# A change to a kernel

A Trainium2 kernel in raw Bass. Each change is traced through the code before it is run; then its result is given, and at the end why.

## The inputs

The reference program's inputs, by name, type and shape:

~~~text
x: float32 [3125, 256]
src: int32 [100000]
dst: int32 [100000]
node_type_24: int32 [3125]
L0_gnn_emb: float32 [24, 256]
L0_gnn_le_W1: float32 [1024, 512]
L0_gnn_le_b1: float32 [1024]
L0_gnn_ln_g: float32 [1024]
L0_gnn_ln_b: float32 [1024]
L0_gnn_le_W2: float32 [256, 1024]
L0_gnn_le_b2: float32 [256]
L0_gnn_W1: float32 [256, 256]
L0_gnn_al1: float32 [4, 64]
L0_gnn_ar1: float32 [4, 64]
L0_gnn_b1: float32 [256]
L0_gnn_W2: float32 [256, 256]
L0_gnn_al2: float32 [4, 64]
L0_gnn_ar2: float32 [4, 64]
L0_gnn_b2: float32 [256]
L0_ffn_gate_w: float32 [256, 8]
L0_ffn_gate_b: float32 [8]
L0_ffn_w1: float32 [8, 256, 1024]
L0_ffn_b1: float32 [8, 1024]
L0_ffn_w2: float32 [8, 1024, 256]
L0_ffn_b2: float32 [8, 256]
L1_gnn_W_w: float32 [256, 256]
L1_gnn_W_b: float32 [256]
L1_gnn_U_w: float32 [256, 256]
L1_gnn_U_b: float32 [256]
L1_gnn_V_w: float32 [256, 256]
L1_gnn_V_b: float32 [256]
L1_gnn_attn_l: float32 [256]
L1_gnn_attn_r: float32 [256]
L1_gnn_gamma: float32 [256]
L1_gnn_beta: float32 [256]
L1_ffn_W1: float32 [256, 1024]
L1_ffn_b1: float32 [1024]
L1_ffn_Wg: float32 [1024, 8]
L1_ffn_bg: float32 [8]
L1_ffn_Wd: float32 [8, 1024, 256]
L1_ffn_bd: float32 [8, 256]
~~~

## The kernel

This version passes the check below. Parts that the changes do not touch are left out, as marked.

~~~python
from contextlib import ExitStack
import numpy as np
import concourse.bass as bass
from concourse import mybir
F32 = mybir.dt.float32
BF16 = mybir.dt.bfloat16
I32 = mybir.dt.int32
U32 = mybir.dt.uint32
ALU = mybir.AluOpType
ACT = mybir.ActivationFunctionType
AX = mybir.AxisListType
ds = bass.ds
P = 128
N = 3125
D = 256
NB = -(-N // P)
# ... lines 17 to 28 left out
HW = HD + 1
# ... lines 30 to 50 left out
CW = 20
NL = 4
CK = NB * CW
SPAN = [(0, 8), (2, 12), (6, 16), (8, 20)]
FULL = ET - 1
SPAN_AT = [NB * sum(hi - lo for lo, hi in SPAN[:j]) for j in range(ET)]
# ... lines 57 to 60 left out
MT = P // H
# ... lines 62 to 70 left out
RR = 4
RING = 12
QP = 32
ST = 3 * QP
NR = -(-NB * QC * H // P)
BIG = float(2.0 ** 100)
def skewed(eng, count, unroll, front, back, peel=0):
    def step(n, k):
        front(n + 1, (k + 1) % unroll)
        back(n, k)
# ... lines 81 to 89 left out
    back(count - 1, (count - 1) % unroll)
# ... lines 91 to 120 left out
    def sem(name):
        sems.append(nc.alloc_semaphore(stage + name))
        return sems[-1]
# ... lines 124 to 231 left out
        sb, ps, sem = alloc(nc, ctx, "sort_")
# ... lines 233 to 325 left out
def stage_encode_count(nc, C, A):
    with ExitStack() as ctx:
        sb, ps, sem = alloc(nc, ctx, "encode_")
# ... lines 329 to 334 left out
        with ExitStack() as early:
# ... lines 336 to 365 left out
            with nc.Block(no_gpsimd_drain=True) as block:
# ... lines 367 to 413 left out
                def _(v):
# ... lines 415 to 425 left out
                    for j, (lo, hi_) in enumerate(SPAN):
                        nc.vector.memset(lower[:, j:j + 1], float(lo)).then_inc(s_lim, 1)
# ... lines 428 to 508 left out
                def _(act):
# ... lines 510 to 519 left out
                    for k in range(4):
                        nc.scalar.copy(flat[:, cuts[k]:cuts[k + 1]], zcol[:, 0:1].broadcast_to([P, cuts[k + 1] - cuts[k]])).then_inc(s_zero, 1)
                    act.wait_ge(s_lw, 2)
                    nc.scalar.copy(lab_w[:, :], p_u[0:ST, :, :].rearrange("p a f -> p (a f)")).then_inc(s_hi, 1)
                    for c in range(FC + 1):
                        if c == 1:
                            act.wait_ge(s_rest, 1)
                            nc.scalar.copy(lab_w[QP:2 * QP, :], part[QP:2 * QP, :]).then_inc(s_hi, 1)
                            nc.scalar.copy(lab_w[2 * QP:ST, :], part[2 * QP:ST, :]).then_inc(s_hi, 1)
                        act.wait_ge(s_p, c + 1)
                        o = w21[:, c, :] if c < FC else b21[:, :]
                        nc.scalar.copy(o, p_z[:, c % 2, 0:D + 2 * H]).then_inc(s_pc, 1)
                    ln_sqrt(nc, act, rstd, s_var, s_std)
                    act.wait_ge(s_rest, 2)
                    nc.scalar.copy(lab_w[2 * QP:ST, :], part[2 * QP:ST, :]).then_inc(s_hi, 1)
# ... lines 535 to 578 left out
        sb, ps, sem = alloc(nc, ctx, "mix_")
# ... lines 580 to 585 left out
        z = sb("z", [P, F]); zT = sb("zT", [P, FC, P]); back = sb("back", [P, P])
# ... lines 587 to 592 left out
        s_sd = sem("s_sd"); s_rs = sem("s_rs"); s_z = sem("s_z"); s_zT = sem("s_zT"); s_zTc = sem("s_zTc")
        s_f = sem("s_f"); s_row = sem("s_row"); s_rowd = sem("s_rowd")
# ... lines 595 to 598 left out
        def own(g, j):
            lo, hi = SPAN[j]
            at = SPAN_AT[j] + (lo * NB if j == FULL else 0)
            return R[g % NL][:, at:at + (hi - lo) * NB]
# ... lines 603 to 606 left out
        def to_count(g, j):
            lo, hi = (0, CW) if j == FULL else SPAN[j]
            return p_c[g % 2][:, lo * NB:hi * NB]
        def counted(g):
            return p_c[g % 2][:, 0:CK].rearrange("p (d b) -> p b d", b=NB)
        with nc.Block(no_gpsimd_drain=True) as block:
            @block.sync
            def _(sp):
                for b in range(NB):
                    sp.wait_ge(s_row, b * 2 + 2)
                    store_features(sp, C, C.tab1, b, s_rowd)
                sp.wait_ge(s_rowd, 32 * NB)
            @block.gpsimd
            def _(gp):
                nc.gpsimd.tensor_scalar(back[:, :], C.iota[:, :], -1.0, None, ALU.mult).then_inc(s_back, 1)
                gp.wait_ge(s_back, 1)
                for g in range(1, CG, 2):
# ... lines 624 to 626 left out
                    for j in range(ET):
                        nc.gpsimd.tensor_scalar(L[g % NL][:, j, :], back[:, :], lowT[:, i, j * CP + p:j * CP + p + 1], None, ALU.is_equal).then_inc(s_Lp, 1)
            @block.vector
            def _(v):
# ... lines 631 to 658 left out
                def inverse(b):
                    v.wait_ge(s_sd, b + 1)
                    nc.vector.reciprocal(rs2[:, :], sd2[:, :]).then_inc(s_rs, 1)
                    v.wait_ge(s_rs, b + 1)
                    nc.vector.scalar_tensor_tensor(out=off2[:, :], in0=mv2[:, 0:1], scalar=-1.0, in1=rs2[:, :], op0=ALU.mult, op1=ALU.mult).then_inc(s_off2, 1)
                def features(b):
                    v.wait_ge(s_f, b + 1)
                    nc.vector.tensor_tensor(feat[:, b, :, 0:HD], p_f[:, 0:D].rearrange("p (h d) -> p h d", h=H), b21[:, 0:D].rearrange("p (h d) -> p h d", h=H), ALU.add).then_inc(s_row, 1)
                    nc.vector.tensor_tensor(C.ler[:, b * 2 * H:(b + 1) * 2 * H], p_f[:, D:D + 2 * H], b21[:, D:D + 2 * H], ALU.add).then_inc(s_row, 1)
# ... lines 668 to 696 left out
            def _(act):
# ... lines 698 to 720 left out
                def copy_x(b):
# ... lines 722 to 724 left out
                    nc.scalar.copy(xT[b % 2][:, :], p_x[:, 0:KC * P]).then_inc(s_xTc, 1)
                    nc.scalar.copy(ohT[b % 2][:, :], p_x[0:ST, KC * P:KC * P + P]).then_inc(s_xTc, 1)
# ... lines 727 to 763 left out
            def _(pe):
# ... lines 765 to 798 left out
                def second(b):
                    pe.wait_ge(s_zTc, b * FC + FC)
                    if b >= 1:
                        pe.wait_ge(s_row, b * 2)
# ... lines 803 to 829 left out
def stage_scores(nc, C, layer):
    with ExitStack() as ctx:
        sb, ps, sem = alloc(nc, ctx, f"scores{layer}_")
# ... lines 833 to 840 left out
        with nc.Block(no_gpsimd_drain=True) as block:
# ... lines 842 to 884 left out
            def _(act):
# ... lines 886 to 891 left out
                nc.scalar.copy(riseT[:, :], p_r[0:NB * H, 0:P]).then_inc(s_rc, 1)
# ... lines 893 to 900 left out
def stage_attend_dense(nc, C, layer):
    with ExitStack() as ctx:
        sb, ps, sem = alloc(nc, ctx, f"dense{layer}_")
# ... lines 904 to 914 left out
        with nc.Block(no_gpsimd_drain=True) as block:
# ... lines 916 to 948 left out
            def _(act):
                with when_near(C, act, 1):
                    def take(c):
# ... lines 952 to 955 left out
                        for a in range(NQ):
                            nc.scalar.copy(part[:, a, 0:n], p_o[c % 2][:, a, 0:n]).then_inc(s_part, 1)
                    def keep(c):
                        for b in range(blocks(c)):
# ... lines 960 to 965 left out
                            for a in range(NQ):
                                lo, hi = a * MT, min(HW, (a + 1) * MT)
                                nc.scalar.copy(to[:, :, lo:hi], p_r[u % 2][0:rows, a, :].rearrange("p (h d) -> p h d", h=H)[:, :, MT - (hi - lo):MT]).then_inc(s_acc, 1)
# ... lines 969 to 972 left out
            def _(pe):
                with when_near(C, pe, 1):
# ... lines 975 to 984 left out
                    for c in range(NDC):
                        n = width(c)
                        for q in range(NB):
# ... lines 988 to 990 left out
                            for a in range(NQ):
                                lo = min(a * MT, HW - MT)
                                for h in range(H):
                                    if a == 0:
                                        pe.wait_ge(s_W, t * H + h + 1)
                                    m = nc.tensor.matmul(p_o[c % 2][h * MT:(h + 1) * MT, a, 0:n], feat[:, q, h, lo:lo + MT], W[t % 2][:, h, 0:n],
# ... lines 997 to 1002 left out
def stage_attend(nc, C, A, table, layer):
    with ExitStack() as ctx:
        sb, ps, sem = alloc(nc, ctx, f"attend{layer}_")
# ... lines 1006 to 1031 left out
        with nc.Block(no_gpsimd_drain=True) as block:
# ... lines 1033 to 1148 left out
            def _(act):
                with when_near(C, act, 0):
                    def front(g, k):
                        act.wait_ge(s_T, g + 1)
                        nc.scalar.copy(ohT[k % 2][:, :], p_oT[:, :]).then_inc(s_cp, 1)
                        nc.scalar.copy(elT[k % 2][:, :], p_eT[0:H, :]).then_inc(s_cp, 1)
                        nc.scalar.activation(pen[k % 2][:, :], p_oT[:, :], ACT.Copy, bias=-1.0).then_inc(s_cp, 1)
                    def back(g, k):
                        act.wait_ge(s_m, g * 4 + 4)
                        nc.scalar.activation(resc[k % 2][:, :], dm[:, :], ACT.Exp).then_inc(s_rc, 1)
                        act.wait_ge(s_sl, g * 2 + 2)
                        nc.scalar.activation(Gw[k % 2][:, :, :, HD], sl[:, :, :], ACT.Exp).then_inc(s_p, 1)
                    front(0, 0)
                    with act.Fori(0, NG // UN - 1) as i:
                        for k in range(UN):
                            g = i * UN + k
                            back(g, k)
                            front(g + 1, (k + 1) % UN)
                    for g in range(NG - UN, NG):
                        back(g, g % UN)
# ... lines 1169 to 1220 left out
def stage_between(nc, C, A):
    with ExitStack() as ctx:
        sb, ps, sem = alloc(nc, ctx, "between_")
# ... lines 1224 to 1228 left out
        p_a = ps("p_a", [P, 512]); p_t = [ps(f"p_t{k}", [P, 512]) for k in range(2)]; p_f = [ps(f"p_fb{k}", [P, 512]) for k in range(2)]
        s_w = sem("s_w"); s_wa = sem("s_wa"); s_wac = sem("s_wac"); s_den = sem("s_den"); s_h = sem("s_h")
        s_t = sem("s_t"); s_tc = sem("s_tc"); s_f = sem("s_f"); s_row = sem("s_row")
        s_rowd = sem("s_rowd")
        feat = C.feat[:, :].rearrange("p (b h d) -> p b h d", h=H, d=HW)
        with nc.Block(no_gpsimd_drain=True) as block:
            @block.sync
            def _(sp):
# ... lines 1237 to 1240 left out
                for b in range(NB):
                    sp.wait_ge(s_row, b * 2 + 2)
                    store_features(sp, C, C.tab2, b, s_rowd)
                sp.wait_ge(s_rowd, 32 * NB)
            @block.vector
            def _(v):
# ... lines 1247 to 1261 left out
                nc.vector.tensor_copy(wg[:, :, D:D + 2 * H], p_a[:, 0:KC * 2 * H].rearrange("p (c h) -> p c h", c=KC)).then_inc(s_wac, 1)
                for b in range(NB):
                    v.wait_ge(s_f, b + 1)
                    nc.vector.tensor_copy(feat[:, b, :, 0:HD], p_f[b % 2][:, 0:D].rearrange("p (h d) -> p h d", h=H)).then_inc(s_row, 1)
                    nc.vector.tensor_copy(C.ler[:, b * 2 * H:(b + 1) * 2 * H], p_f[b % 2][:, D:D + 2 * H]).then_inc(s_row, 1)
# ... lines 1267 to 1278 left out
            def _(pe):
# ... lines 1280 to 1288 left out
                project_attention_vectors(nc, p_a, wgr, alr, s_wa)
                turn(1)
                pe.wait_ge(s_wac, 1)
                for b in range(NB):
                    pe.wait_ge(s_tc, (b + 1) * KC)
                    if b >= 2:
                        pe.wait_ge(s_row, (b - 1) * 2)
# ... lines 1296 to 1300 left out
def stage_route(nc, C, A):
    with ExitStack() as ctx:
        sb, ps, sem = alloc(nc, ctx, "route_")
# ... lines 1304 to 1322 left out
        with nc.Block(no_gpsimd_drain=True) as block:
# ... lines 1324 to 1357 left out
            def _(v):
# ... lines 1359 to 1479 left out
                nc.vector.scalar_tensor_tensor(out=C.back[:, :], in0=ixf[:, :], scalar=float(CAP), in1=pos[:, :], op0=ALU.mult, op1=ALU.add).then_inc(s_v, 1)
# ... lines 1481 to 1484 left out
            def _(act):
                for b in range(NB + 1):
# ... lines 1487 to 1489 left out
                    if b >= 1:
# ... lines 1491 to 1493 left out
                        nc.scalar.copy(xT[(b - 1) % 2][:, :], p_t[(b - 1) % 2][:, 0:KC * P]).then_inc(s_tc, 1)
# ... lines 1495 to 1530 left out
def stage_experts(nc, C, A):
    with ExitStack() as ctx:
        sb, ps, sem = alloc(nc, ctx, "experts_")
# ... lines 1534 to 1559 left out
        with nc.Block(no_gpsimd_drain=True) as block:
# ... lines 1561 to 1720 left out
                    k = e % 2
                    if e == NE - 1:
                        v.wait_ge(s_ix, 16 * (QN // 2))
                        v.wait_ge(s_ixg, 16 * (QN - QN // 2))
                        nc.vector.tensor_tensor(C.dlq[:, :, 0:QR], C.ixq[:, :, :, 1], base[:, :].unsqueeze(2).broadcast_to([P, QN, QR]), ALU.subtract).then_inc(s_dl, 1)
                        v.wait_ge(s_mixed, 16 * (NB + 1))
                        by_block = base[:, :].rearrange("p (b j) -> p b j", j=H)
                        nc.vector.tensor_tensor(C.dlq[:, :, QR].rearrange("p (b j) -> p b j", j=H), C.mixed[:, 0:NB, 1:2].broadcast_to([P, NB, H]), by_block, ALU.subtract).then_inc(s_dl, 1)
                        nc.vector.tensor_tensor(C.dlq[:, :, QR + 1].rearrange("p (b j) -> p b j", j=H), C.mixed[:, NB:NB + 1, 1:2].broadcast_to([P, NB, H]), by_block, ALU.subtract).then_inc(s_dl, 1)
                    for t in range(TS):
                        n, w = e * TS + t, wide[t]
                        v.wait_ge(s_y, n + 1)
                        if t == 0 and e >= 2:
                            v.wait_ge(s_yd[k], (e - k) * 16)
                        shared(p_y[0:w, n % 2, 0:D], b2[0:w, e * D:(e + 1) * D], C.eshare[0:w, e * CS // P + t:e * CS // P + t + 1], safe[k][0:w, t, :], w)
                v.wait_ge(s_dl, 3)
            @block.scalar
            def _(act):
                for e in range(NE):
                    act.wait_ge(s_t, e + 1)
                    nc.scalar.copy(xT[:, :, :], p_t[:, :, 0:CAP]).then_inc(s_tc, 1)
                    for c in range(FC):
                        act.wait_ge(s_h, e * FC + c + 1)
                        nc.scalar.activation(hT[:, c, :], p_h[:, c % 2, 0:CAP], ACT.Relu, bias=b1[:, e, c:c + 1]).then_inc(s_hc, 1)
            @block.tensor
            def _(pe):
                def turn(e):
                    k = e % 2
                    pe.wait_ge(s_x[k], 16 * TS * (e // 2 + 1))
                    if e >= 1:
                        pe.wait_ge(s_tc, e)
                    for t in range(TS):
                        w = wide[t]
                        for c in range(KC):
                            m = nc.tensor.transpose(p_t[:, c, t * P:t * P + w], xi[k][0:w, t, c * P:c * P + P], C.ident[0:w, 0:w])
                    m.then_inc(s_t, 1)
                def hidden(e):
                    k = e % 2
                    pe.wait_ge(s_tc, e + 1)
                    if e >= 2:
                        pe.wait_ge(s_w1[k], 16 * (e // 2))
                    for c in range(FC):
                        n = e * FC + c
                        if n >= 2:
                            pe.wait_ge(s_hc, n - 1)
                        for kc in range(KC):
                            m = nc.tensor.matmul(p_h[:, c % 2, 0:CAP], w1[k][:, kc, c * P:c * P + P], xT[:, kc, :], start=(kc == 0), stop=(kc == KC - 1))
                        m.then_inc(s_h, 1)
                        if n == FC - 2:
                            pe.wait_ge(s_q, 2)
                            pe.wait_ge(s_b, QK + 6)
                            nc.tensor.matmul(p_q[:, 0:QN + 2], onesq[:, :], below[:, :], start=True, stop=True).then_inc(s_tot, 1)
                def outputs(e):
                    k = e % 2
                    pe.wait_ge(s_hc, e * FC + FC)
                    if e >= 2:
                        pe.wait_ge(s_w2[k], 16 * (e // 2))
                    for t in range(TS):
                        n, w = e * TS + t, wide[t]
                        if n >= 2:
                            pe.wait_ge(s_yc, n - 1)
                        for c in range(FC):
                            m = nc.tensor.matmul(p_y[0:w, n % 2, 0:D], hT[:, c, t * P:t * P + w], w2[k][:, c, :], start=(c == 0), stop=(c == FC - 1))
                        m.then_inc(s_y, 1)
                turn(0)
                for e in range(NE):
                    hidden(e)
                    if e + 1 < NE:
                        turn(e + 1)
                    outputs(e)
def stage_gated_in(nc, C, A):
    with ExitStack() as ctx:
        sb, ps, sem = alloc(nc, ctx, "gated_in_")
        w3 = sb("w3", [P, KC, 3 * D]); b3 = sb("b3", [1, 3 * D]); al = sb("al", [P, D]); ar = sb("ar", [P, D]); onesS = sb("onesSg", [ST, P], BF16)
        b3S = sb("b3S", [ST, 3 * D], BF16); b3m = sb("b3m", [1, 3 * D], BF16); s_bs = sem("s_bs")
        yb = [sb(f"yb{k}", [P, D]) for k in range(4)]
        st = sb("st", [P, NB * 6]); mv = sb("mv", [P, NB * 2]); rstd = sb("rstd", [P, NB])
        xn = [sb(f"xng{k}", [P, D]) for k in range(2)]; xT = [sb(f"xTg{k}", [P, KC * P]) for k in range(2)]
        row = [sb(f"rowg{k}", [P, 2 * D]) for k in range(2)]; us = [sb(f"us{k}", [P, D]) for k in range(2)]
        wf = [sb(f"wf{k}", [P, D]) for k in range(2)]
# ... lines 1801 to 1807 stand in the diff
        dlb = sb("dlb", [P, NB * QC * H], BF16); dlT = sb("dlT", [P, NR, P], BF16); p_d = ps("p_dg", [P, NR, P], BF16)
        s_db = sem("s_db"); s_dT = sem("s_dT"); s_dc = sem("s_dc"); s_dw = sem("s_dw")
        with nc.Block(no_gpsimd_drain=True) as block:
            @block.sync
            def _(sp):
                sp.dma_start(w3[:, :, :], A["w3"].rearrange("(c p) f -> p c f", p=P)).then_inc(s_w, 16)
                sp.dma_start(b3[:, :], A["b3"].rearrange("(a f) -> a f", a=1)).then_inc(s_w, 16)
                sp.dma_start(al[:, :], A["attn_l"].partition_broadcast(P)).then_inc(s_w, 16)
                sp.dma_start(ar[:, :], A["attn_r"].partition_broadcast(P)).then_inc(s_w, 16)
                sp.wait_ge(s_dc, 2)
                rest = NB * QC * H - (NR - 1) * P
# ... lines 1819 to 1825 stand in the diff
                    sp.wait_ge(s_sp, b * 5 + 5)
                    sp.dma_start(C.wr_d[:, b * P:(b + 1) * P, :].rearrange("s p d -> p s d"), wp[k][:, :, :]).then_inc(s_wd[k], 16)
                for b in range(NB + 1):
                    if b < NB:
                        back(b, b % 2)
                    if b >= 1:
                        parts(b - 1, (b - 1) % 2)
                sp.wait_ge(s_wd[0], 16 * ((NB + 1) // 2))
                sp.wait_ge(s_wd[1], 16 * (NB // 2))
                sp.wait_ge(s_dw, 32)
                sp.wait_ge(s_rowd[0], 32 * ((NB + 1) // 2))
                sp.wait_ge(s_rowd[1], 32 * (NB // 2))
# ... lines 1838 to 1844 stand in the diff
                        part = wp[k][:, s, :]
                        nc.gpsimd.tensor_copy(part, wf[k][:, :]).then_inc(s_sp, 1)
                        if s < 2:
                            hold(gp, s_sp, b * 5 + s * 2 + 1, s_spg)
                            nc.gpsimd.tensor_tensor(wf[k][:, :], wf[k][:, :], part, ALU.subtract).then_inc(s_sp, 1)
                            gp.wait_ge(s_sp, b * 5 + s * 2 + 2)
                def gather(b):
                    from_step(4, gp, s_ya, b, b - 3)
                    gp.indirect_dma_start(out=yb[b % 4][:, :], out_offset=None, in_=C.ffn_out[:, :],
                                          in_offset=bass.IndirectOffsetOnAxis(ap=C.back[:, b:b + 1], axis=0)).then_inc(s_yb[b % 4], 16)
                late = 6
                nc.gpsimd.memset(b3S[:, :], 0.0).then_inc(s_bs, 1)
                for b in range(NB + late):
                    if b == late - 2:
                        gp.wait_ge(s_w, 64)
                        gp.wait_ge(s_bs, 1)
                        nc.gpsimd.tensor_copy(b3S[0:1, :], b3[:, :]).then_inc(s_bs, 1)
                        gp.wait_ge(s_bs, 2)
                        nc.gpsimd.tensor_tensor(b3[:, :], b3[:, :], b3S[0:1, :], ALU.subtract).then_inc(s_bs, 1)
                        gp.wait_ge(s_bs, 3)
                        nc.gpsimd.tensor_copy(b3m[:, :], b3[:, :]).then_inc(s_bs, 1)
                        nc.gpsimd.tensor_copy(b3S[QP:QP + 1, :], b3[:, :]).then_inc(s_bs, 1)
                        gp.wait_ge(s_bs, 5)
                        nc.gpsimd.tensor_tensor(b3[:, :], b3[:, :], b3m[:, :], ALU.subtract).then_inc(s_bs, 1)
                        gp.wait_ge(s_bs, 6)
                        nc.gpsimd.tensor_copy(b3S[2 * QP:2 * QP + 1, :], b3[:, :]).then_inc(s_bs, 1)
                    if b < NB:
                        gather(b)
                    if b >= late:
                        split(b - late, (b - late) % 2)
            @block.vector
            def _(v):
                nc.vector.memset(onesS[:, :], 1.0).then_inc(s_one, 1)
                def add_experts(b):
                    yk = yb[b % 4]
                    x = C.X[:, b * D:b * D + D]
                    v.wait_ge(s_yb[b % 4], 16 * (b // 4 + 1))
                    nc.vector.scalar_tensor_tensor(out=x, in0=yk[:, :], scalar=C.kept[:, b:b + 1], in1=x, op0=ALU.mult, op1=ALU.add).then_inc(s_ya, 1)
                    v.wait_ge(s_ya, b + 1)
                    nc.vector.bn_stats(st[:, b * 6:b * 6 + 6], x).then_inc(s_y, 1)
                    v.wait_ge(s_y, b + 1)
                    nc.vector.bn_aggr(mv[:, b * 2:b * 2 + 2], st[:, b * 6:b * 6 + 6]).then_inc(s_st, 1)
                    v.wait_ge(s_st, b + 1)
                    nc.vector.tensor_scalar(rstd[:, b:b + 1], mv[:, b * 2 + 1:b * 2 + 2], 1e-5, None, ALU.add).then_inc(s_var, 1)
                def front(b, k):
                    v.wait_ge(s_std, b + 1)
                    nc.vector.reciprocal(rstd[:, b:b + 1], rstd[:, b:b + 1]).then_inc(s_rs, 1)
                    v.wait_ge(s_rs, b + 1)
                    from_step(2, v, s_t, b, b - 1)
                    nc.vector.tensor_scalar(xn[k][:, :], C.X[:, ds(b * D, D)], mv[:, ds(b * 2, 1)], rstd[:, ds(b, 1)],
                                            ALU.subtract, ALU.mult).then_inc(s_xn, 1)
                    v.wait_ge(s_xn, b + 1)
                    x = C.X[:, b * D:(b + 1) * D]
                    nc.vector.tensor_tensor(x, x, xn[k][:, :], ALU.add).then_inc(s_x, 1)
                def back(b, k):
                    v.wait_ge(s_a, b * 2 + 1)
                    if not isinstance(b, int) or b >= 2:
                        v.wait_ge(s_rowd[k], (b - k) * 16)
                    nc.vector.tensor_tensor(row[k][:, 0:D], p_a[k][:, 0, 0:D], al[:, :], ALU.mult).then_inc(s_row, 1)
# ... lines 1904 to 1912 stand in the diff
                    if 1 <= b <= NB:
                        front(b - 1, (b - 1) % 2)
                    if b == 1:
                        v.wait_ge(s_w, 64)
                    if b >= 3:
                        back(b - 3, (b - 3) % 2)
                v.wait_ge(s_x, NB)
            @block.scalar
            def _(act):
                nc.scalar.copy(dlb[:, :].rearrange("p (b i j) -> p b i j", i=QC, j=H), C.dlq[:, :, :].rearrange("p (b j) i -> p b i j", j=H)).then_inc(s_db, 1)
                act.wait_ge(s_dT, 1)
                nc.scalar.copy(dlT[:, 0:NR - 1, :], p_d[:, 0:NR - 1, :]).then_inc(s_dc, 1)
                rest = NB * QC * H - (NR - 1) * P
                nc.scalar.copy(dlT[0:rest, NR - 1, :], p_d[0:rest, NR - 1, :]).then_inc(s_dc, 1)
                def front(b, k):
                    act.wait_ge(s_var, b + 1)
                    nc.scalar.activation(rstd[:, ds(b, 1)], rstd[:, ds(b, 1)], ACT.Sqrt).then_inc(s_std, 1)
                def back(b, k):
                    act.wait_ge(s_t, b + 1)
# ... lines 1932 to 1942 stand in the diff
                for n in range(NR):
                    w = min(P, NB * QC * H - n * P)
                    t = nc.tensor.transpose(p_d[0:w, n, :], dlb[:, n * P:n * P + w], C.identb[:, :])
                t.then_inc(s_dT, 1)
                pe.wait_ge(s_w, 64)
                pe.wait_ge(s_one, 1)
                pe.wait_ge(s_bs, 7)
                def turn(b, k):
                    pe.wait_ge(s_xn, b + 1)
                    if b >= 2:
                        pe.wait_ge(s_tc, b - 1)
                    for c in range(KC):
                        t = nc.tensor.transpose(p_t[k][:, c * P:c * P + P], xn[k][:, c * P:c * P + P], C.ident[:, :])
                    t.then_inc(s_t, 1)
# ... lines 1957 to 1963 stand in the diff
                        nc.tensor.matmul(p_a[k][:, a, 0:w], onesS[:, :], b3S[:, lo:lo + w], start=False, stop=True).then_inc(s_a, 1)
                turn(0, 0)
                for b in range(NB):
                    if b + 1 < NB:
                        turn(b + 1, (b + 1) % 2)
                    products(b, b % 2)
def when_even(C, eng, want):
    return eng.If(eng.value_load(C.even[0:1, 0:1], min_val=0, max_val=1) == want)
def stage_strips(nc, C, A):
    with ExitStack() as ctx:
        sb, ps, sem = alloc(nc, ctx, "strips_")
        G = [C.Wd[:, k * FC * D:(k + 1) * FC * D].rearrange("p (h d) -> p h d", h=H) for k in range(NE)] + [sb(f"G{k}", [P, H, 2 * D]) for k in range(NE, RING)]
        row = [sb(f"row{k}", [ST, H, P], BF16) for k in range(RR)]; ipt = sb("ipt", [ST, P]); ip = sb("ip", [ST, 1])
        oh = [sb(f"oh{k}", [P, H, QP]) for k in range(4)]; nil = sb("nil", [P, 2 * D], BF16)
        ohT = [sb(f"ohT{k}", [ST, H * P], BF16) for k in range(2)]
        tv = [sb(f"tv{k}", [P, H, D]) for k in range(2)]; wrs = [sb(f"wrs{k}", [ST, H, D], BF16) for k in range(3)]
        sv = [sb(f"sv{k}", [P, H, 2 * D]) for k in range(2)]
        total = sb("total", [P, 2 * D]); h = total[:, 0:D]; den = total[:, D:2 * D]; U = [sb(f"U{k}", [P, D]) for k in range(2)]
        gam = sb("gam", [P, D]); bet = sb("bet", [P, D]); w1 = sb("w1", [P, KC, F]); wgt = sb("wg", [P, FC, NE]); bg = sb("bg", [P, NE])
        b1 = sb("b1", [P, FC]); wgp = sb("wgp", [P, FC, QP]); sel = sb("sel", [P, NE]); LT = sb("LT", [P, P])
        st = sb("st", [P, 6]); mv = sb("mv", [P, 2]); rstd = sb("rstd", [P, 1]); st2 = sb("st2", [P, 6]); mv2 = sb("mv2", [P, 2]); rstd2 = sb("rstd2", [P, 1])
        xn = [sb(f"xn{k}", [P, D]) for k in range(2)]; xT = sb("xT", [P, KC * P]); HT = sb("HT", [P, F]); hrow = sb("hrow", [P, F])
        p_b = ps("p_b", [P, H, D]); p_s = ps("p_s", [P, H, D])
        p_sg = [ps(f"p_sg{k}", [P, 2 * D]) for k in range(2)]; p_h = ps("p_h", [P, F])
        s_g = [sem(f"s_g{k}") for k in range(RING)]
        Gs = sb("Gs", [P, 1, 2 * D]); s_gs = sem("s_gs")
        s_row = [sem(f"s_row{k}") for k in range(RR)]; s_ip = sem("s_ip"); s_wr = [sem(f"s_wr{k}") for k in range(3)]; s_oT = sem("s_oT"); s_nil = sem("s_nil"); s_oh = sem("s_oh"); s_b = sem("s_b"); s_t = sem("s_t")
        s_s = sem("s_s"); s_s2 = sem("s_s2"); s_use = sem("s_use"); s_sg = sem("s_sg"); s_tot = sem("s_tot")
        s_u = [sem(f"s_u{k}") for k in range(2)]; s_w = sem("s_w"); s_wg = sem("s_wg"); s_l4 = sem("s_l4"); s_lt = sem("s_lt"); s_d = sem("s_d"); s_ur = sem("s_ur"); s_var = sem("s_var"); s_std = sem("s_std")
        s_q = sem("s_q"); s_var2 = sem("s_var2"); s_std2 = sem("s_std2"); s_n = sem("s_n"); s_xn = sem("s_xn"); s_tr = sem("s_tr"); s_hr = sem("s_hr"); s_hd = sem("s_hd"); s_xd = sem("s_xd"); s_Wd = sem("s_Wd")
        s_t2 = sem("s_t2"); s_tc = sem("s_tc"); s_h = sem("s_h"); s_he = sem("s_he"); s_l = sem("s_l"); s_lg = sem("s_lg")
        BS = QR + 1
        def ffn(b):
            return p_s[:, :, :].rearrange("p h d -> p (h d)") if b == NB - 1 else p_h
        def rowed(b):
            return tv[0][:, :, :].rearrange("p h d -> p (h d)") if b == NB - 1 else hrow[:, :]
        def strips(g):
            b, i = divmod(g, QC)
            return min(H, QB - b * H) if i < QR else 1 if i == QR else 0
        def wide(g):
            return H if g % QC < QR else 1
        def slot(g):
            b, i = divmod(g, QC)
            return b * BS + min(i, QR)
        def arrived(g):
            return s_g[slot(g) % RING] if g % QC <= QR else s_gs
        def last_user(n):
            b, i = divmod(n, BS)
            return b * QC + i
        def last_of(k):
            return last_user(max(n for n in range(k, NB * BS, RING)))
        def landed(g):
            return 16 * sum(strips(n) for n in range(g + 1) if arrived(n) is arrived(g)) if g % QC <= QR else 16
        def rows(g):
            return G[slot(g) % RING][:, 0:wide(g), :] if g % QC <= QR else Gs[:, :, :]
        def each_step(group, tail):
            for g in range(NG4):
                group(g)
                b, i = divmod(g, QC)
                for back in (3, 2, 1):
                    if b >= back:
                        tail(b - back, i + (back - 1) * QC)
            last, one, two = NB - 1, QC, 2 * QC
            for b, i in ((last, 0), (last - 2, two), (last, 1), (last - 2, two + 1), (last - 1, one + 2), (last, 2), (last - 1, one + 3), (last, 3),
                         (last - 2, two + 2), (last - 2, two + 3), (last - 1, one + 4), (last - 2, two + 4), (last - 2, two + 5), (last, one + 2), (last, one + 3),
                         (last - 1, one + 5), (last - 1, one + 6), (last - 1, one + 7), (last, one + 4), (last - 1, one + 9),
                         (last, one + 5), (last, one + 6), (last, one + 7),
                         (last - 1, two), (last - 1, two + 1), (last - 1, two + 2), (last - 1, two + 3), (last - 1, two + 4), (last - 1, two + 5),
                         (last, one + 9), (last, two), (last, two + 1), (last, two + 2), (last, two + 3), (last, two + 4), (last, two + 5)):
                tail(b, i)
        with nc.Block(no_gpsimd_drain=True) as block:
            @block.sync
            def _(sp):
                with when_even(C, sp, 1):
                    def load_row(g):
                        if g >= RR:
                            sp.wait_ge(s_oT, g - RR + 1)
                        sp.dma_start(row[g % RR][:, :, :].rearrange("p j e -> p (j e)"),
                                     C.dlr_d[g * H:(g + 1) * H, :].rearrange("j e -> (j e)").partition_broadcast(ST)).then_inc(s_row[g % RR], 16)
                    def load_wr(b):
                        for s in range(3):
# ... lines 2045 to 2104 left out
            def _(v):
                with when_even(C, v, 1):
                    def masks(g):
                        b, i = divmod(g, QC)
                        v.wait_ge(s_row[g % RR], 16 * (g // RR + 1))
                        if g >= 2:
                            v.wait_ge(s_b, g - 1)
                        nc.vector.tensor_scalar(ohT[g % 2][:, :], row[g % RR][:, :, :].rearrange("p j e -> p (j e)"), ip[:, 0:1], None, ALU.is_equal).then_inc(s_oT, 1)
# ... lines 2113 to 2192 left out
            def _(act):
                with when_even(C, act, 1):
# ... lines 2195 to 2202 left out
                    def tail(b, i):
                        if i == 0:
# ... lines 2205 to 2207 left out
                            nc.scalar.copy(total[:, 0:D], p_sg[b % 2][:, 0:D]).then_inc(s_tot, 1)
# ... lines 2209 to 2215 left out
                        if i == QC + 4:
# ... lines 2217 to 2219 left out
                            nc.scalar.copy(xT[:, :], ffn(b)[:, 0:KC * P]).then_inc(s_tc, 1)
# ... lines 2221 to 2229 left out
                        if i == 2 * QC + 1:
# ... lines 2231 to 2233 left out
                            nc.scalar.copy(LT[:, :], ffn(b)[:, 0:P]).then_inc(s_lt, 1)
                        if i == 2 * QC + 3:
# ... lines 2236 to 2238 left out
                            nc.scalar.copy(rowed(b)[:, 0:512], ffn(b)[:, 0:512]).then_inc(s_hr, 1)
                        if i == 2 * QC + 5:
                            act.wait_ge(s_tr, 2 * b + 2)
                            nc.scalar.copy(rowed(b)[:, 512:F], ffn(b)[:, 512:F]).then_inc(s_hr, 1)
# ... lines 2243 to 2322 left out
def stage_gated(nc, C, A):
    with ExitStack() as ctx:
        sb, ps, sem = alloc(nc, ctx, "gated_")
# ... lines 2326 to 2352 left out
        with nc.Block(no_gpsimd_drain=True) as block:
# ... lines 2354 to 2416 left out
            def _(act):
                with when_even(C, act, 0):
                    def columns(g, k):
                        act.wait_ge(s_T, g + 1)
                        from_step(2, act, s_b, g, g - 1)
                        nc.scalar.copy(ohT[k % 2][:, :], p_oT[k % 2][:, 0:EG]).then_inc(s_cp, 1)
                        from_step(UN, act, s_sg, g, g - UN + 1)
                        nc.scalar.copy(oh[k][:, :, :], ohb[k % 2][:, :, :]).then_inc(s_oh, 1)
# ... lines 2425 to 2469 left out
def hidden_loops(nc, w1, b1, xT, HT, p_t, p_h, s_t, s_tc, s_h, s_hc, s_used):
# ... lines 2471 to 2480 left out
    def copy_x(act, b, k):
        act.wait_ge(s_t, b + 1)
        from_step(2, act, s_h, b, b * 2 - 2)
        nc.scalar.copy(xT[k % 2][:, :], p_t[k % 2][:, 0:KC * P]).then_inc(s_tc, 1)
# ... lines 2485 to 2493 left out
def stage_gate(nc, C, A):
    with ExitStack() as ctx:
        sb, ps, sem = alloc(nc, ctx, "gate_")
# ... lines 2497 to 2514 left out
        with nc.Block(no_gpsimd_drain=True) as block:
# ... lines 2516 to 2547 left out
            def _(v):
                with when_even(C, v, 0):
# ... lines 2550 to 2561 left out
                    def first_ln(c):
                        lo, hi = chunk(c)
                        for b in range(lo, hi):
                            raw(b, b * 4)
                        v.wait_ge(s_r, hi * 4)
                        nc.vector.tensor_scalar(rstd[:, lo:hi], mv3[:, lo:hi, 1], 1e-6, None, ALU.add).then_inc(s_var, 1)
# ... lines 2568 to 2579 left out
                    def second_ln(c):
                        lo, hi = chunk(c)
                        v.wait_ge(s_std, c + 1)
                        nc.vector.reciprocal(rstd[:, lo:hi], rstd[:, lo:hi]).then_inc(s_inv, 1)
                        v.wait_ge(s_inv, c + 1)
                        for b in range(lo, hi):
                            affine(b, b * 5)
                        v.wait_ge(s_q, hi * 5)
                        nc.vector.tensor_scalar(rstd2[:, lo:hi], mv23[:, lo:hi, 1], 1e-5, None, ALU.add).then_inc(s_var2, 1)
                    def ready(c):
                        lo, hi = chunk(c)
                        v.wait_ge(s_std2, c + 1)
                        nc.vector.reciprocal(rstd2[:, lo:hi], rstd2[:, lo:hi]).then_inc(s_inv2, 1)
                        v.wait_ge(s_inv2, c + 1)
                        for b in range(lo, hi):
# ... lines 2595 to 2611 left out
            def _(act):
                with when_even(C, act, 0):
                    def root(c):
                        lo, hi = chunk(c)
                        act.wait_ge(s_var, c + 1)
                        nc.scalar.activation(rstd[:, lo:hi], rstd[:, lo:hi], ACT.Sqrt).then_inc(s_std, 1)
                    def root2(c):
                        lo, hi = chunk(c)
                        act.wait_ge(s_var2, c + 1)
                        nc.scalar.activation(rstd2[:, lo:hi], rstd2[:, lo:hi], ACT.Sqrt).then_inc(s_std2, 1)
                    def rows(b):
                        for a in range(2):
# ... lines 2624 to 2626 left out
                            nc.scalar.copy(hrow[:, a * 512:(a + 1) * 512], p_r[:, :]).then_inc(s_hr, 1)
# ... lines 2628 to 2645 left out
            def _(pe):
                with when_even(C, pe, 0):
# ... lines 2648 to 2666 left out
                    def back(b, k):
                        matmuls(pe, b, k)
                        if not isinstance(b, int) or b >= 1:
                            gate(b - 1, 1 - k)
                    front(0, 0)
                    for b in range(NB):
                        if b + 1 < NB:
                            front(b + 1, (b + 1) % 2)
                        back(b, b % 2)
                    gate(NB - 1, (NB - 1) % 2)
def stage_dense(nc, C, A, out):
    with ExitStack() as ctx:
        sb, ps, sem = alloc(nc, ctx, "dense_")
# ... lines 2680 to 2697 left out
        with nc.Block(no_gpsimd_drain=True) as block:
# ... lines 2699 to 2834 left out
            def _(act):
                act.wait_ge(s_nil, 1)
                for k in range(4):
# ... lines 2838 to 2840 left out
                    for lo in range(0, F + D, 512):
                        nc.scalar.copy(hx[k][:, lo:min(lo + 512, F + D)], nil[:, 0:min(512, F + D - lo)]).then_inc(s_room, 1)
                for t in range(NT):
                    if t >= 2:
                        act.wait_ge(s_y, t - 1)
                    for a in range(2):
                        act.wait_ge(s_t, t * 2 + a + 1)
                        nc.scalar.copy(HT[t % 2][:, a * 512:(a + 1) * 512], p_t[t % 2][:, a, :]).then_inc(s_hc, 1)
# ... lines 2849 to 2891 left out
def build(nc, A, out):
# ... lines 2893 to 2909 left out
    with ExitStack() as ctx:
        sb, ps, sem = alloc(nc, ctx)
# ... lines 2912 to 2915 left out
        C.kept = sb("kept", [P, NB]); C.back = sb("back", [P, NB], I32)
# ... lines 2917 to 2950 left out
        sb, ps, sem = alloc(nc, ctx)
# ... lines 2952 to 2999 left out
~~~

## The check

Each version is built for the chip and then run in the instruction-level simulator with its race detector on. The run must end, and the outputs must be finite and agree with the reference within bounds. A version can fail by a data race, a semaphore race, a deadlock, NaN or inf, wrong values, a read of memory that it has not written, or a refusal by the build. The simulator fills memory that was never written with NaN and refuses most reads of bytes that still belong to an earlier tile. The race detector takes semaphore waits and drains, with what follows from them, as order. Queue order serves between TensorE's matmuls and transposes, except in the row-tile case below; on another engine it does not order a compute instruction's write after an earlier compute instruction's read, whatever the distance. It also counts as data races, when nothing orders them, two engines on one PSUM bank and 32-partition quadrant, reads included; two matmuls from different row tiles of one tiling mode into one bank and quadrant; and two Pool instructions in which different Q7 cores both read or both write the same 16 partitions, the cores being counted from each operand's start partition. A wait on an engine's compute instruction covers its earlier compute instructions. Most reads of SBUF or PSUM bytes last written under another tensor's name are refused, padding included.

## Change 1, to the kernel above

~~~diff
--- before.py
+++ after.py
@@ -1801,7 +1801,7 @@
         wp = [sb(f"wp{k}", [P, 3, D], BF16) for k in range(2)]
         s_wd = [sem(f"s_wd{k}") for k in range(2)]
         p_t = [ps(f"p_tg{k}", [P, 512]) for k in range(2)]; p_a = [ps(f"p_ag{k}", [P, 2, 512]) for k in range(2)]
-        s_rs = sem("s_rs"); s_sp = sem("s_sp"); s_spg = sem("s_spg")
+        s_rs = sem("s_rs"); s_sp = sem("s_sp"); s_spg = sem("s_spg"); s_pass = sem("s_pass")
         s_w = sem("s_w"); s_yb = [sem(f"s_yb{k}") for k in range(4)]; s_y = sem("s_y"); s_ya = sem("s_ya"); s_st = sem("s_st"); s_var = sem("s_var"); s_std = sem("s_std")
         s_one = sem("s_one"); s_xn = sem("s_xn"); s_t = sem("s_t"); s_tc = sem("s_tc"); s_a = sem("s_a"); s_row = sem("s_row"); s_x = sem("s_x")
         s_rowd = [sem(f"s_rowd{k}") for k in range(2)]
@@ -1819,7 +1819,8 @@
                 sp.dma_start(C.dlr_d[0:(NR - 1) * P, :].rearrange("(n p) e -> p n e", p=P), dlT[:, 0:NR - 1, :]).then_inc(s_dw, 16)
                 sp.dma_start(C.dlr_d[(NR - 1) * P:NB * QC * H, :], dlT[0:rest, NR - 1, :]).then_inc(s_dw, 16)
                 def back(b, k):
-                    sp.wait_ge(s_row, b * 4 + 4)
+                    sp.wait_ge(s_row, b * 2 + 1)
+                    sp.wait_ge(s_pass, b * 2 + 2)
                     sp.dma_start(C.tab3[ds(b * P, P), :], row[k][:, :]).then_inc(s_rowd[k], 16)
                     sp.dma_start(C.u_d[ds(b * P, P), :], us[k][:, :]).then_inc(s_rowd[k], 16)
                 def parts(b, k):
@@ -1838,7 +1839,7 @@
             @block.gpsimd
             def _(gp):
                 def split(b, k):
-                    gp.wait_ge(s_row, b * 4 + 2)
+                    gp.wait_ge(s_row, b * 2 + 2)
                     if b >= 2:
                         gp.wait_ge(s_wd[k], 16 * (b // 2))
                     for s in range(3):
@@ -1904,9 +1905,6 @@
                     if not isinstance(b, int) or b >= 2:
                         v.wait_ge(s_sp, b * 5 - 5)
                     nc.vector.tensor_tensor(wf[k][:, :], p_a[k][:, 0, 0:D], ar[:, :], ALU.mult).then_inc(s_row, 1)
-                    v.wait_ge(s_a, b * 2 + 2)
-                    nc.vector.tensor_copy(us[k][:, :], p_a[k][:, 0, D:2 * D]).then_inc(s_row, 1)
-                    nc.vector.tensor_copy(row[k][:, D:2 * D], p_a[k][:, 1, 0:D]).then_inc(s_row, 1)
                 for b in range(NB + 3):
                     if b < NB:
                         add_experts(b)
@@ -1932,11 +1930,20 @@
                     if b >= 2:
                         act.wait_ge(s_a, b * 2 - 2)
                     nc.scalar.copy(xT[k][:, :], p_t[k][:, 0:KC * P]).then_inc(s_tc, 1)
+                def taken(b, k):
+                    act.wait_ge(s_a, b * 2 + 2)
+                    if b >= 2:
+                        act.wait_ge(s_rowd[k], (b - k) * 16)
+                    nc.scalar.copy(row[k][:, D:2 * D], p_a[k][:, 1, 0:D]).then_inc(s_pass, 1)
+                    nc.scalar.copy(us[k][:, :], p_a[k][:, 0, D:2 * D]).then_inc(s_pass, 1)
                 front(0, 0)
-                for b in range(NB):
+                for b in range(NB + 1):
                     if b + 1 < NB:
                         front(b + 1, (b + 1) % 2)
-                    back(b, b % 2)
+                    if b < NB:
+                        back(b, b % 2)
+                    if b >= 1:
+                        taken(b - 1, (b - 1) % 2)
             @block.tensor
             def _(pe):
                 pe.wait_ge(s_db, 1)
@@ -1957,7 +1964,8 @@
                 def products(b, k):
                     pe.wait_ge(s_tc, b + 1)
                     if b >= 2:
-                        pe.wait_ge(s_row, (b - 1) * 4)
+                        pe.wait_ge(s_row, (b - 1) * 2)
+                        pe.wait_ge(s_pass, (b - 1) * 2)
                     for a, lo, w in ((0, 0, 2 * D), (1, 2 * D, D)):
                         for kc in range(KC):
                             nc.tensor.matmul(p_a[k][:, a, 0:w], xT[k][:, kc * P:kc * P + P], w3[:, kc, lo:lo + w], start=(kc == 0), stop=False)
~~~

### Trace

**Step 1. The diff, hunk by hunk.**
- Line 1801: adds the semaphore `s_pass`.
- Line 1819: SP's `back` waits `s_row >= 2b+1` and `s_pass >= 2b+2` in place of `s_row >= 4b+4`, before storing `row[k]` and `us[k]`.
- Line 1838: Pool's `split` waits `s_row >= 2b+2` in place of `4b+2`.
- Line 1904: VectorE's `back` loses its wait on `s_a >= 2b+2` and the two copies that filled `us[k]` and `row[k][:, D:2*D]`.
- Line 1932: ScalarE gains `taken(b, k)` with those two copies out of `p_a[k]`, each incrementing `s_pass`. Its loop runs to `NB + 1`, with `taken(b-1)` last in a trip.
- Line 1957: PE's `products` waits `s_row >= 2(b-1)` and `s_pass >= 2(b-1)`.

**Step 2. Counts.** VectorE now increments `s_row` twice per block. The first is the `al` product into `row[k][:, 0:D]`, giving 2b+1. The second is the `ar` product into `wf[k]`, giving 2b+2. SP needs only the first, and Pool's `wf` read needs the second. `s_pass` reaches 2b+2 after block b's second copy. For b=0 the SP waits are 1 and 2, for b=12 they are 25 and 26, and for b=24 they are 49 and 50. PE at b=2 needs `s_row` 2 and `s_pass` 2, meaning block 0's readers are done; at b=24 it needs 46 and 46, block 22. The counts agree, and each semaphore has increments from one engine only.

**Step 3. SBUF buffers across the engine move.** Does ScalarE overwrite `us[k]` or `row[k]` while their stores still read them? `taken(b)` waits `s_rowd[k] >= (b-k)*16`. At b=2, k=0 that is 32, both stores of block 0; at b=3, k=1 it is 32 on the other semaphore; at b=24 it is 384, twelve blocks of two. The full increments show that both DMAs have finished. VectorE keeps the same wait for its half of `row[k]`. The halves are columns 0:256 and 256:512, so the two writers share no bytes. The `act.wait_ge(s_rowd[k], (b - k) * 16)` line settles this.

**Step 4. Legality.** A ScalarE copy from fp32 PSUM to fp32 SBUF, 256 columns wide, is allowed; ScalarE can read PSUM. No tensor was added, so no space changes.

**Step 5. Can the new ScalarE waits lock?** In ScalarE trip 1 the order is `front(2)`, `back(1)`, `taken(0)`. `taken(0)` needs `s_a >= 2`, from `products(0)`, which needs `s_tc >= 1` from ScalarE's `back(0)` in trip 0. `turn(1)` precedes `products(0)` on PE and supplies the `s_t` that `back(1)` needs. In a middle trip, say 10, `taken(9)` needs `products(9)`, which needs `s_tc >= 10` from trip 9, `s_pass >= 16` from `taken(7)`, and `s_row >= 16` from VectorE's `back(7)`. VectorE reaches `back(7)` in its trip 10 after `front(9)`, whose square root was issued in ScalarE trip 8.

The store of block 7 that `taken(9)` waits on stands on SP after `parts(5)`. Pool reaches `split(5)` after `gather(11)`, at most an `s_ya` count of 8, which VectorE passed earlier. The final trip, 25, runs only `taken(24)`. The printed waits show no cycle.

**Step 6. PSUM banks of `p_a[k]`.** The tensor is `[P, 2, 512]`, and a bank is 2 KiB, 512 fp32, per partition. `p_a[k][:, 0, :]` fills one bank, and a 512-column matmul output `p_a[k][:, 0, 0:2*D]` must lie within one. `p_a[k][:, 1, 0:D]` is in the next. The readers are now:
- VectorE, `p_a[k][:, 0, 0:D]` twice: bank 0 of the pair, all four quadrants.
- ScalarE, `p_a[k][:, 1, 0:D]`: bank 1.
- ScalarE, `p_a[k][:, 0, D:2 * D]`: bank 0 again, all four quadrants.

The Trainium skill's PSUM page states that two engines on one bank and quadrant at once raise `PSUM_COLLISION`, ScalarE read with VectorE read included, disjoint columns included. Different columns therefore do not separate these. What orders VectorE's two products against the `us` copy?

**Step 7. Searching for that order, block 0.** ScalarE before its `us` copy has waited `s_a >= 2`, a PE count, and in the same trip `s_var >= 3` and `s_t >= 2`. `s_var >= 3` comes from VectorE's `add_experts(2)` in VectorE trip 2, while `back(0)` is in trip 3. No wait on `s_row` stands in `taken`.

In the other direction, VectorE's `back(0)` waits `s_a >= 1` and has passed `s_std >= 3` in `front(2)`. That increment is from ScalarE's `front(2)`, which is issued before `taken(0)`. VectorE never waits on `s_pass`. Neither direction has a path.

**Step 8. A middle and the last block.** For b=10 both engines wait `s_rowd[0] >= 160`, covering block 8 only. VectorE's extra `s_sp >= 45` covers Pool's `split(8)`. The newest `s_var` seen by ScalarE is 13, `add_experts(12)`, before VectorE's `back(10)` in trip 13; the newest `s_std` VectorE has seen is 13, before `taken(10)`. For b=24 ScalarE waits `s_a >= 50` and `s_rowd[0] >= 384`, and VectorE waits `s_a >= 49`, the same store count, and `s_sp >= 115`. All concern earlier blocks or PE. The pair is unordered in all 25 blocks.

**Step 9. Bank 1 and the refill.** VectorE no longer reads bank 1, so ScalarE is alone there after PE. VectorE may read bank 0 while PE still writes bank 1, a different bank. The refill by `products(b+2)` waits for both `s_row` and `s_pass`, so PE does not collide with either reader.

**Step 10. Weighing.** One fault remains: VectorE's `al` and `ar` products and ScalarE's `us` copy read one bank and the same quadrants with no semaphore between them. No schedule supplies the order, and the detector counts reads against reads. It arises at block 0, before any value would be compared, and no hang precedes it. The forecast is a data race on bank 0 of `p_a[0]`.

Verdict before the run: it fails with a data race (chance of passing: 4 in 100).

### Result

The version failed with a data race.

~~~text
PsumBankConflict: PSUM bank conflict (core 0): Activation READ(gated_in_p_ag0) and the earlier DVE READ(gated_in_p_ag0) both use PSUM bank 2, partitions 0-31, and nothing orders them: the earlier instruction is DVE instruction #3435 and engine Activation is only synchronized with DVE instructions through #3425.
Prior Instruction I-26711 : DVE TensorTensor out=[dt.float32@gated_in_wf0_set:[[256, 128], [1, 256]]] in=[dt.float32@gated_in_p_ag0_set:[[1024, 128], [1, 256]], dt.float32@gated_in_ar_set:[[256, 128], [1, 256]]] op=AluOpType.mult  update:S[gated_in_s_row]++1
Current Instruction I-27171 : ACT TensorCopy out=[dt.float32@gated_in_us0_set:[[256, 128], [1, 256]]] in=[dt.float32@gated_in_p_ag0_set+256:[[1024, 128], [1, 256]]]  update:S[gated_in_s_pass]++1
~~~

## Trying a fix

Steps 6 and 7 found it: Activation's `us0` copy and DVE instruction #3435, the `ar` product into `wf0`, read `gated_in_p_ag0`, bank 2; Activation is synchronized only through #3425. `taken` must wait for `s_row` at b * 2 + 2; the opposite order would delay `split`.

~~~diff
--- before.py
+++ after.py
@@ -1936,4 +1936,5 @@
                         act.wait_ge(s_rowd[k], (b - k) * 16)
                     nc.scalar.copy(row[k][:, D:2 * D], p_a[k][:, 1, 0:D]).then_inc(s_pass, 1)
+                    act.wait_ge(s_row, b * 2 + 2)
                     nc.scalar.copy(us[k][:, :], p_a[k][:, 0, D:2 * D]).then_inc(s_pass, 1)
                 front(0, 0)
~~~

The count b * 2 + 2 covers both VectorE products of block b, so the `us` copy follows them; `products(b+2)` still waits for both readers. The new risk is a deadlock: `taken(b)` now needs VectorE's trip b + 3, whose `front(b+2)` needs a square root that ScalarE issues earlier in trip b + 1. The final trips need no further root. Bank 1 remains ScalarE's alone, so a hidden second fault looks unlikely. Chance of passing: 92 in 100.

The patched version passed the check.

The run confirms that `s_row` at b * 2 + 2 supplies the missing order and that no deadlock follows in the simulator; the patched version was not run on a chip. The wait cures the fault and keeps both copies on ScalarE. It gives up the overlap of the `us` copy with this block's products, and holds ScalarE's later work behind them. Making VectorE wait for `s_pass` instead is another place, which no run tested.

## Why change 1 failed

The deciding rule is in the check's text and the Trainium skill's PSUM page: two engines on one bank and quadrant collide, reads and disjoint columns included. Before change 1 all these reads stood on VectorE, so none of them could meet a read by another engine. On a chip, not run, the page says overlapping reads raise an error and mostly return wrong data.

The trace in hindsight. The forecast was right, for the right cause: steps 6 and 7 hold and decide the case. Step 8's "covering block 8 only" is false: 160 is five blocks of 32, the even blocks 0, 2, 4, 6 and 8. None is block 10, so its finding stands. Step 5's Pool count rests on `from_step`, whose body is left out. The first result supports step 10's order, since the race was met before any hang. It does not test the later blocks that step 8 also calls unordered; the patched version orders every block by the same wait, and passed.

To carry over. When PSUM accesses move from one engine to another, list by bank and quadrant which engines still access each, and look for an order by semaphores or drains between every such pair, within a block and across blocks; disjoint columns give no protection.
